# A change to a kernel

A Trainium2 kernel in raw Bass. Each change is traced through the code before it is run; then its result is given, and at the end why.

## The inputs

The reference program's inputs, by name, type and shape:

~~~text
L0_attn_hidden_states: float32 [2, 2048, 256]
L0_attn_wq: float32 [256, 1024]
L0_attn_wk: float32 [256, 1024]
L0_attn_wv: float32 [256, 1024]
L0_attn_wo: float32 [1024, 256]
L0_attn_rel_bias: float32 [32, 16]
L0_ffn_gate_w: float32 [8, 256]
L0_ffn_gate_b: float32 [8]
L0_ffn_expert_w: float32 [8, 256, 256]
L0_ffn_expert_b: float32 [8, 256]
~~~

## The kernel

This version passes the check below.

~~~python
import numpy as np
import concourse.bass as bass
from concourse import mybir
from contextlib import ExitStack
B, S, D = 2, 2048, 256
H, DK = 16, 64
PAIRS = H // 2
BUCKETS = 32
E = 8
KT = D // 128
TT = S // 128
QC = 512
CHUNKS = S // QC
QT = QC // 128
BAND = 3 * 128
EPS = 1e-5
M_UNIT = 256.0
STEPS = B * CHUNKS * TT
BAND_STEPS = [3, 5, 8, 10, 13, 15]
BUCKET_FROM = [0, 1, 2, 3, 4, 5, 6, 7, 8, 12, 16, 23, 32, 46, 64, 91]
MAX_ROW = 96
W_UNIT = 64.0
def key_tiles(c):
    near = [j for j in range(QT * c - 1, QT * c + QT + 1) if 0 <= j < TT]
    order = [j for j in range(TT) if j not in near]
    for n, j in enumerate(near):
        order.insert(BAND_STEPS[n], j)
    return order
def band_span(c, j):
    lo, hi = max(128 * (j - 1), QC * c), min(128 * (j + 2), QC * (c + 1))
    return (lo - QC * c, hi - QC * c, lo - 128 * (j - 1)) if lo < hi else None
def pre_span(i, kc):
    lo, hi = max(128 * (i - 1), 512 * kc), min(128 * (i + 2), 512 * (kc + 1))
    return (lo - 512 * kc, hi - 512 * kc, lo - 128 * (i - 1)) if lo < hi else None
PIECES = QT * 2 * 4
PER_STEP = PIECES // TT
AHEAD = 5
LAST_PRE = TT - 1 - AHEAD
DVE_TILES = [4, 5, 9, 13]
POOL_TILES = [n for n in range(TT) if n not in DVE_TILES]
PSUM_P = len(POOL_TILES) - 1
PSUM_V = len(DVE_TILES) - 1
RING = 4
SLOTS = B * CHUNKS
FILLS = 3 * 4
G_ALL = SLOTS * PAIRS
FF = E * KT
LN_STEPS = 2 * TT + 7
JOBS = {0: ("proj", 0), 2: ("den", 0), 4: ("y", 0), 5: ("y", 1), 6: ("y", 2), 7: ("y", 3), 8: ("proj", 1), 10: ("proj", 2),
        11: ("max", 0), 14: ("proj", 3)}
def piece_of(u):
    return u // 8, u // 2 % 4, u % 2
def jobs_of(g):
    out = []
    for s, (kind, n) in sorted(JOBS.items()):
        if kind == "proj":
            if g % CHUNKS == CHUNKS - 1:
                continue
            n += 4 * (g % CHUNKS)
        out.append((s, kind, n))
    return out
def shape_tables():
    rp = np.arange(-255, 256)
    bucket = np.array([max(n for n in range(16) if BUCKET_FROM[n] <= abs(r)) + 16 * (r > 0) for r in rp])
    hot = (np.arange(BUCKETS)[:, None] == bucket[None, :]).astype(np.float32)
    onehot = np.zeros((BUCKETS, 2, 512), np.float32)
    onehot[:, 0, :511] = hot[:, ::-1]
    onehot[:, 1, :511] = hot
    rows = np.zeros((32, 3, TT), np.float32)
    r, j = np.arange(32)[:, None], np.arange(TT)[None, :]
    rows[:, 0] = j - r // 2 >= 2
    rows[:, 1] = j == r // 2
    rows[:, 2, 0] = np.arange(32) % 2 == 0
    rows[:, 2, 1] = np.arange(32) % 2 == 1
    return onehot, rows, np.eye(128, dtype=np.float32)
def layer(nc, x, w_pairs, wo, rel_bias, gate_wT, gate_b, expert_wT, expert_bT, onehot, rows, eye, out, w_scratch, t_scratch):
    f32, f16 = mybir.dt.float32, mybir.dt.float16
    ACT, ALU, AX = mybir.ActivationFunctionType, mybir.AluOpType, mybir.AxisListType
    ctx = ExitStack()
    with ctx:
        def sb(name, shape, dt):
            return ctx.enter_context(nc.sbuf_tensor(name, shape, dt))
        def pb(name, shape, dt):
            return ctx.enter_context(nc.psum_tensor(name, shape, dt))
        def sem(name):
            return ctx.enter_context(nc.semaphore(name))
        xh = sb("xh", [128, KT, B * S], f16)
        xl = sb("xl", [128, KT, B * S], f16)
        y = sb("y", [128, B * TT, D], f32)
        qk = sb("qk", [128, 16 * S], f16)
        v = sb("v", [128, B, TT, 128], f32)
        prob = sb("prob", [128, RING, 2, QC], f32)
        accv = sb("accv", [128, 2, QC], f32)
        accp = sb("accp", [128, 2, QC], f32)
        o_raw = sb("o_raw", [128, 2, QC], f32)
        rden = sb("rden", [128, 2, QT], f32)
        t1 = sb("t1", [128, 2, BAND], f32)
        t2f = sb("t2f", [128, 2, BAND], f32)
        t2 = sb("t2", [128, 2, BAND], f16)
        w3 = sb("w3", [128, 3, KT, 128], f32)
        wh = sb("wh", [128, 3, KT, 128], f16)
        wl = sb("wl", [128, 3, KT, 128], f16)
        wo_p = [sb(f"wo_p{n}", [128, D], f32) for n in range(2)]
        ident = sb("ident", [128, 128], f32)
        ident16 = sb("ident16", [128, 128], f16)
        ones = sb("ones", [128, 128], f32)
        mpart = sb("mpart", [128, 2 * QT, 4], f32)
        mcol = sb("mcol", [128, 2 * QT], f32)
        mrow = sb("mrow", [2 * QT, 128], f16)
        rowc = sb("rowc", [96, 3, TT], f32)
        far = sb("far", [96, 6, H], f32)
        far16 = sb("far16", [96, H], f16)
        farv = sb("farv", [96, H + 2], f32)
        rb = sb("rb", [BUCKETS, 3, H], f32)
        stats = sb("stats", [128, TT, 6], f32)
        mv = sb("mv", [128, TT, 2], f32)
        var = sb("var", [128, TT], f32)
        std = sb("std", [128, TT], f32)
        rstd = sb("rstd", [128, TT], f32)
        newton = sb("newton", [128, TT], f32)
        psums = sb("psums", [128, KT, TT // 4], f32)
        pooled = sb("pooled", [128, KT], f32)
        gwT = sb("gwT", [128, KT, E], f32)
        eb = sb("eb", [128, FF], f32)
        g1 = sb("g1", [1, 8, E], f32)
        gate = sb("gate", [128, E], f32)
        def area(n, lo=0, hi=128):
            return qk[lo:hi, 2 * S * n:2 * S * (n + 1)]
        def by_query(n):
            return [area(n + b).rearrange("p (c h q) -> p c h q", c=CHUNKS, h=2) for b in range(B)]
        def by_key(n):
            return [area(n + b).rearrange("p (h s) -> p h s", h=2) for b in range(B)]
        q1 = by_query(0)
        q2 = by_query(2)
        k1 = by_key(4)
        k2 = by_key(6)
        xr = qk[:, 0:8 * S].bitcast(f32).rearrange("p (t d) -> p t d", d=D)
        ewh = area(4).rearrange("p (k n) -> p k n", k=KT)
        ewl = area(5).rearrange("p (k n) -> p k n", k=KT)
        xn = area(6).bitcast(f32).rearrange("p (r n) -> p r n", r=2)
        pflat = prob[:, :, :, :].rearrange("p r h q -> p (r h q)")
        ewf = pflat.rearrange("p (k n) -> p k n", k=KT)
        ge = prob[:, :, :, :].rearrange("p r h q -> p (r h) q")
        hot = pflat[0:BUCKETS, 0:1024].rearrange("p (n u) -> p n u", n=2)
        by_dist = pflat[0:H, 1024:2048].rearrange("p (n u) -> p n u", n=2)
        accf = [accv, accp]
        st = pb("st", [128, 4, 512], f32)
        pre = pb("pre", [128, 2, 512], f32)
        po = pb("po", [128, 512], f32)
        pm = pb("pm", [128, 512], f32)
        consts_in = sem("consts_in")
        rel_in = sem("rel_in")
        set_pool = sem("set_pool")
        set_v = sem("set_v")
        dist_ready = sem("dist_ready")
        dist_out = sem("dist_out")
        scratch_out = sem("scratch_out")
        tables_out = sem("tables_out")
        x_in = [sem(f"x_in{b}") for b in range(B)]
        xr_in = [sem(f"xr_in{b}") for b in range(B)]
        ew_in = sem("ew_in")
        ew_hi = sem("ew_hi")
        ew_lo = sem("ew_lo")
        w_in = sem("w_in")
        w_hi = sem("w_hi")
        w_lo = sem("w_lo")
        t1_in = sem("t1_in")
        t2_in = sem("t2_in")
        t2_cast = sem("t2_cast")
        fill = sem("fill")
        hi_a = sem("hi_a")
        lo_v = sem("lo_v")
        v_a = sem("v_a")
        far_set = sem("far_set")
        q_dup = sem("q_dup")
        k_dup = sem("k_dup")
        pre_ready = sem("pre_ready")
        pre_used = sem("pre_used")
        m_col = sem("m_col")
        m_tr = sem("m_tr")
        m_row = sem("m_row")
        m_in = sem("m_in")
        st_ready = sem("st_ready")
        band_in = sem("band_in")
        exp_done = sem("exp_done")
        pv_done = sem("pv_done")
        o_out = sem("o_out")
        sum_v = sem("sum_v")
        sum_p = sem("sum_p")
        joined = sem("joined")
        den_ready = sem("den_ready")
        den_out = sem("den_out")
        wo_in = [sem("wo_in0"), sem("wo_in1")]
        y_ready = sem("y_ready")
        y_add = sem("y_add")
        y_zero = sem("y_zero")
        lnv = sem("lnv")
        ln_add = sem("ln_add")
        ln_sq = sem("ln_sq")
        xn_ready = sem("xn_ready")
        tr_ready = sem("tr_ready")
        xh_a = sem("xh_a")
        xl_v = sem("xl_v")
        res = sem("res")
        gv = sem("gv")
        g_log = sem("g_log")
        g_exp = sem("g_exp")
        g_bc = sem("g_bc")
        gate_set = sem("gate_set")
        ff_ready = sem("ff_ready")
        gelu_done = sem("gelu_done")
        ff_acc = sem("ff_acc")
        ft_ready = sem("ft_ready")
        ft_out = sem("ft_out")
        out_done = sem("out_done")
        block = ctx.enter_context(nc.Block())
        NBAND = sum(band_span(c, j) is not None for c in range(CHUNKS) for j in range(TT)) * B
        GROUPS = TT // 4
        def step_of(n):
            g, s = divmod(n % STEPS, TT)
            return g, s, key_tiles(g % CHUNKS)[s]
        def band_of(n):
            g, s, j = step_of(n)
            return band_span(g % CHUNKS, j)
        def sums_before(i, n):
            g, s = divmod(n, TT)
            mine = DVE_TILES if s in DVE_TILES else POOL_TILES
            return (i * SLOTS + g + 1) * (len(mine) - 1) + max(mine.index(s), 1)
        def pieces_of(g, s):
            return [(1 + (s + AHEAD) // TT, PER_STEP * ((s + AHEAD) % TT) + n) for n in range(PER_STEP)]
        @block.sync
        def _(sp):
            for b in range(B):
                sp.dma_start(y[:, TT * b:TT * b + TT, :], x[b, :, :].rearrange("(t p) d -> p t d", p=128)).then_inc(x_in[b], 16)
            sp.dma_start(ident[:, :], eye).then_inc(consts_in, 16)
            sp.dma_start(hot, onehot).then_inc(consts_in, 16)
            sp.dma_start(rowc[64:96, :, :], rows).then_inc(consts_in, 16)
            sp.dma_start(rb[:, 0, :], rel_bias).then_inc(rel_in, 16)
            sp.dma_start(rb[:, 1, :], rel_bias[15:16, :].broadcast_to((BUCKETS, H))).then_inc(rel_in, 16)
            sp.dma_start(far[64:96, 0, :], rel_bias[31:32, :].broadcast_to((32, H))).then_inc(rel_in, 16)
            sp.dma_start(far[64:96, 1, :], rel_bias[15:16, :].broadcast_to((32, H))).then_inc(rel_in, 16)
            sp.dma_start(w3[:, :, :, :].rearrange("p n k c -> p (n k c)"), w_pairs[0, :, :]).then_inc(w_in, 16)
            sp.dma_start(gwT[:, :, :], gate_wT.rearrange("(k p) e -> p k e", p=128)).then_inc(consts_in, 16)
            sp.dma_start(eb[:, :], expert_bT).then_inc(consts_in, 16)
            sp.dma_start(g1[0:1, 0, :], gate_b).then_inc(consts_in, 16)
            sp.wait_ge(dist_out, 2)
            sp.dma_start(w_scratch, by_dist).then_inc(scratch_out, 16)
            sp.wait_ge(scratch_out, 16)
            for n in range(2):
                for to, heads in ((0, H), (H, 2)):
                    src = w_scratch[:, n, 127:127 + BAND]
                    src = bass.AP(src.tensor, src.offset, [[1024, heads], [-1, 128], [1, BAND]])
                    sp.dma_start(t_scratch[n, to:to + heads, :, :], src).then_inc(tables_out, 16)
            sp.wait_ge(tables_out, 64)
            sp.dma_start(t2f[:, :, :], t_scratch[1, 0:2, :, :].rearrange("h p u -> p h u")).then_inc(t2_in, 16)
            def duplicates(count, b):
                sp.wait_ge(hi_a, count * 16 + 8)
                sp.dma_start(q2[b][0:64, :, :, :], q1[b][0:64, :, :, :]).then_inc(q_dup, 16)
                sp.wait_ge(hi_a, count * 16 + 16)
                sp.dma_start(k2[b][64:128, :, :], k1[b][0:64, :, :]).then_inc(k_dup, 16)
            def max_in(G, g):
                sp.wait_ge(m_row, G + 1)
                sp.dma_start(q1[g // CHUNKS][MAX_ROW:MAX_ROW + 1, g % CHUNKS, :, :].rearrange("p h (t q) -> p (h t) q", q=128),
                             mrow[:, :]).then_inc(m_in, 16)
            duplicates(0, 0)
            max_in(0, 0)
            with sp.Fori(0, PAIRS) as i:
                sp.wait_ge(band_in, i * NBAND + 1)
                sp.dma_start(t1[:, :, :], t_scratch[0, bass.ds(2 * i, 2), :, :].rearrange("h p u -> p h u")).then_inc(t1_in, 16)
                sp.wait_ge(w_lo, i + 1)
                sp.wait_ge(w_hi, i + 1)
                sp.dma_start(w3[:, :, :, :].rearrange("p n k c -> p (n k c)"),
                             w_pairs[bass.ds(i + 1, 1), :, :].rearrange("a p n -> p (a n)")).then_inc(w_in, 16)
                sp.wait_ge(t2_cast, i + 1)
                sp.dma_start(t2f[:, :, :], t_scratch[1, bass.ds(2 * i + 2, 2), :, :].rearrange("h p u -> p h u")).then_inc(t2_in, 16)
                for g in range(SLOTS):
                    if g < 2:
                        sp.wait_ge(y_ready, (i * SLOTS + g) * QT + 1)
                        sp.dma_start(wo_p[g][:, :], wo[bass.ds(i * 128, 128), :]).then_inc(wo_in[g], 16)
                    if g % CHUNKS == 2:
                        duplicates(i * B + g // CHUNKS + 1, 1 - g // CHUNKS)
                    max_in(i * SLOTS + g + 1, (g + 1) % SLOTS)
            sp.wait_ge(y_ready, QT * G_ALL + 1)
            sp.wait_ge(exp_done, STEPS * PAIRS + 4)
            sp.wait_ge(pv_done, STEPS * PAIRS + RING)
            sp.wait_ge(sum_v, (G_ALL + 1) * PSUM_V)
            sp.wait_ge(sum_p, (G_ALL + 1) * PSUM_P)
            sp.wait_ge(q_dup, 16 * (B * PAIRS + 1))
            sp.wait_ge(m_in, 16 * (G_ALL + 1))
            for b in range(B):
                sp.dma_start(xr[:, TT * b:TT * b + TT, :], x[b, :, :].rearrange("(t p) d -> p t d", p=128)).then_inc(xr_in[b], 16)
                if b == 0:
                    sp.dma_start(ewf, expert_wT.rearrange("(k p) n -> p k n", p=128)).then_inc(ew_in, 16)
            for b in range(B):
                sp.wait_ge(res, (2 * b + 2) * TT)
                sp.dma_start(out[b, :, :].rearrange("(t p) d -> p t d", p=128), xr[:, TT * b:TT * b + TT, :]).then_inc(out_done, 16)
            sp.wait_ge(out_done, 16 * B)
        @block.gpsimd
        def _(pool):
            nc.gpsimd.memset(ones[:, :], 1.0).then_inc(set_pool, 1)
            nc.gpsimd.memset(wo_p[1][:, :], 0.0).then_inc(set_pool, 1)
            pool.nop().then_inc(sum_p, PSUM_P)
            with pool.Fori(0, PAIRS) as i:
                for n in range(STEPS):
                    g, s, _ = step_of(n)
                    G = i * SLOTS + g
                    if s in POOL_TILES[1:]:
                        k = POOL_TILES.index(s)
                        pool.wait_ge(exp_done, i * STEPS + n + 3)
                        if k == 1:
                            pool.wait_ge(joined, G + 1)
                            a, d = prob[:, POOL_TILES[0] % RING, :, :], prob[:, s % RING, :, :]
                        else:
                            pool.wait_ge(sum_p, (G + 1) * PSUM_P + k - 1)
                            a, d = accp[:, :, :], prob[:, s % RING, :, :]
                        nc.gpsimd.tensor_tensor(accp[:, :, :], a, d, ALU.add).then_inc(sum_p, 1)
                    if s == TT - 1:
                        pool.wait_ge(sum_p, (G + 2) * PSUM_P)
                        pool.wait_ge(sum_v, (G + 2) * PSUM_V)
                        nc.gpsimd.tensor_tensor(accv[:, :, :], accv[:, :, :], accp[:, :, :], ALU.add).then_inc(joined, 1)
        @block.tensor
        def _(pe):
            def transposes(k):
                for g in range(GROUPS):
                    n = k * GROUPS + g
                    pe.wait_ge(xn_ready, n + 1)
                    if n >= 2:
                        pe.wait_ge(xh_a, KT * (n - 1))
                        pe.wait_ge(xl_v, KT * (n - 1))
                    for a in range(KT):
                        for t in range(4):
                            last = nc.tensor.transpose(st[:, 2 * (g % 2) + a, 128 * t:128 * t + 128],
                                                       xn[:, g % 2, D * t + 128 * a:D * t + 128 * a + 128], ident[:, :])
                    last.then_inc(tr_ready, 1)
            def project(b, f, bank):
                if f < 8:
                    cols = slice(S * b + QC * (f % 4), S * b + QC * (f % 4) + QC)
                    terms = [(w[:, f // 4, k, :], t[:, k, cols]) for k in range(KT) for w, t in ((wh, xh), (wl, xh), (wh, xl))]
                    for n, (w, t) in enumerate(terms):
                        last = nc.tensor.matmul(bank, w, t, start=(n == 0), stop=(n == len(terms) - 1))
                else:
                    for t in range(4):
                        at = S * b + 128 * (4 * (f - 8) + t)
                        terms = [(t_[:, k, at:at + 128], w[:, 2, k, :]) for k in range(KT) for w, t_ in ((wh, xh), (wl, xh), (wh, xl))]
                        for n, (t_, w) in enumerate(terms):
                            last = nc.tensor.matmul(bank[:, 128 * t:128 * t + 128], t_, w, start=(n == 0), stop=(n == len(terms) - 1))
                last.then_inc(fill, 1)
            def scores_wait(i, n):
                g, s, j = step_of(n)
                b, c = divmod(g, CHUNKS)
                G = i * SLOTS + n // TT
                if s == 0:
                    pe.wait_ge(m_in, (G + 1) * 16)
                    if c == 0:
                        P = i * B + n // (CHUNKS * TT)
                        pe.wait_ge(q_dup, P * 16 + 16)
                        pe.wait_ge(k_dup, P * 16 + 16)
                        pe.wait_ge(lo_v, P * 16 + 16)
                pe.wait_ge(exp_done, i * STEPS + n + 1)
            def scores_head(n, h):
                g, s, j = step_of(n)
                b, c = divmod(g, CHUNKS)
                o = st[:, 2 * (n % 2) + h, :]
                nc.tensor.matmul(o, k1[b][0:MAX_ROW + 1, h, 128 * j:128 * j + 128], q1[b][0:MAX_ROW + 1, c, h, :],
                                 start=True, stop=False)
                last = nc.tensor.matmul(o, k2[b][:, h, 128 * j:128 * j + 128], q2[b][:, c, h, :], start=False, stop=True)
                if h == 1:
                    last.then_inc(st_ready, 1)
            def piece(G, g, u):
                b, c = divmod(g, CHUNKS)
                t, kc, h = piece_of(u)
                pe.wait_ge(pre_used, G * PIECES + u + 1)
                o = pre[:, u % 2, :]
                span = pre_span(QT * c + t, kc)
                last = nc.tensor.matmul(o, q1[b][0:MAX_ROW, c, h, 128 * t:128 * t + 128],
                                        k1[b][0:MAX_ROW, h, 512 * kc:512 * kc + 512], start=True, stop=span is None)
                if span:
                    lo, hi, at = span
                    last = nc.tensor.matmul(o[:, lo:hi], ident16[:, :], t2[:, h, at:at + hi - lo], start=False, stop=True)
                last.then_inc(pre_ready, 1)
            def maxima(G):
                pe.wait_ge(m_col, G + 1)
                nc.tensor.transpose(pm[0:2 * QT, 0:128], mcol[:, :], ident[:, :]).then_inc(m_tr, 1)
            def values(i, n):
                g, s, j = step_of(n)
                pe.wait_ge(exp_done, i * STEPS + n + 3)
                if s == 0:
                    pe.wait_ge(o_out, 2 * (i * SLOTS + g) + 2)
                    if g % CHUNKS == 0:
                        pe.wait_ge(v_a, (i * B + g // CHUNKS) * 4 + 4)
                for h in range(2):
                    last = nc.tensor.matmul(po[64 * h:64 * h + 64, :], v[:, g // CHUNKS, j, 64 * h:64 * h + 64],
                                            prob[:, n % RING, h, :], start=(s == 0), stop=(s == TT - 1))
                last.then_inc(pv_done, 1)
            def denominators(G):
                pe.wait_ge(joined, G + 1)
                for h in range(2):
                    for t in range(QT):
                        last = nc.tensor.matmul(pm[:, QT * h + t:QT * h + t + 1], accv[:, h, 128 * t:128 * t + 128], ones[:, 0:1],
                                                start=True, stop=True)
                last.then_inc(den_ready, 1)
            def output(G, t, w, loads):
                if t == 0:
                    pe.wait_ge(o_out, 2 * G + 2)
                    if w == 1:
                        pe.wait_ge(set_pool, 2)
                    if loads is not None:
                        pe.wait_ge(wo_in[w], 16 * loads)
                for h in range(2):
                    last = nc.tensor.matmul(pm[:, D * h:D * h + D], o_raw[:, h, 128 * t:128 * t + 128], wo_p[w][:, :],
                                            start=True, stop=True)
                last.then_inc(y_ready, 1)
            def bank_left(i, g, job):
                s, kind, n = job
                G = i * SLOTS + g
                if kind == "den":
                    pe.wait_ge(den_out, G + 1)
                elif kind == "y":
                    pe.wait_ge(y_add, (G * QT + n + 1) * 2 + 2)
                elif kind == "max":
                    pe.wait_ge(m_row, G + 2)
                elif n < 8:
                    pe.wait_ge(lo_v, (i * B + g // CHUNKS + 1) * 16 + 2 * n + 2)
                else:
                    pe.wait_ge(v_a, (i * B + g // CHUNKS + 1) * 4 + n - 7)
            pe.nop().then_inc(pv_done, RING)
            pe.nop().then_inc(y_ready, 1)
            pe.wait_ge(consts_in, 16 * 6)
            pe.wait_ge(set_v, 1)
            for n in range(2):
                nc.tensor.matmul(pre[0:H, n, :], rb[:, 2, :], hot[:, n, :], start=True, stop=True).then_inc(dist_ready, 1)
            for b in range(B):
                transposes(b)
            pe.wait_ge(w_hi, 1)
            pe.wait_ge(w_lo, 1)
            pe.wait_ge(xh_a, B * KT * GROUPS)
            pe.wait_ge(xl_v, B * KT * GROUPS)
            for f in range(FILLS):
                if f >= 4:
                    if f < 12:
                        pe.wait_ge(lo_v, 2 * min(f - 3, 8))
                project(0, f, st[:, f % 4, :])
            pe.wait_ge(far_set, 2)
            pe.wait_ge(t2_cast, 1)
            pe.wait_ge(dist_out, 2)
            for u in range(PIECES):
                piece(0, 0, u)
            maxima(0)
            pe.wait_ge(v_a, 4)
            for n in range(2):
                scores_wait(0, n)
                for h in range(2):
                    scores_head(n, h)
            for u in range(PER_STEP * AHEAD):
                piece(1, 1, u)
            pe.wait_ge(set_pool, 2)
            with pe.Fori(0, PAIRS) as i:
                before = (SLOTS - 1, jobs_of(SLOTS - 1)[-1])
                for n in range(STEPS):
                    g, s, _ = step_of(n)
                    G = i * SLOTS + g
                    scores_wait(i, n + 2)
                    for h, (ahead, u) in enumerate(pieces_of(g, s)):
                        to = g + ahead
                        scores_head(n + 2, h)
                        if u == 0 and to % CHUNKS == 0:
                            pe.wait_ge(far_set, (i * B + g // CHUNKS + 1) * 2 + 2)
                            pe.wait_ge(hi_a, (i * B + g // CHUNKS + 1) * 16 + 16)
                            if to == SLOTS:
                                pe.wait_ge(t2_cast, i + 2)
                        piece(i * SLOTS + to, to % SLOTS, u)
                    if n % 2 == 0:
                        continue
                    values(i, n - 1)
                    values(i, n)
                    for at, kind, k in jobs_of(g):
                        if at not in (s - 1, s):
                            continue
                        if before[0] > g:
                            bank_left(i - 1, *before) if before[1][1] != "max" else pe.wait_ge(m_row, G + 1)
                        else:
                            bank_left(i, *before)
                        before = (g, (at, kind, k))
                        if kind == "proj":
                            if k == 0 and g == CHUNKS:
                                pe.wait_ge(w_hi, i + 2)
                                pe.wait_ge(w_lo, i + 2)
                            project(1 - g // CHUNKS, k, pm[:, :])
                        elif kind == "den":
                            denominators(G)
                        elif kind == "y":
                            output(G, k, 0 if g else 1, (i + 1) if g else None)
                        else:
                            maxima(G + 1)
            pe.wait_ge(m_row, G_ALL + 1)
            denominators(G_ALL)
            pe.wait_ge(den_out, G_ALL + 1)
            pe.wait_ge(wo_in[1], 16 * PAIRS)
            for t in range(QT):
                if t:
                    pe.wait_ge(y_add, (G_ALL * QT + t) * 2 + 2)
                output(G_ALL, t, 1, None)
            pe.wait_ge(y_add, (G_ALL + 1) * QT * 2 + 2)
            def back(b, t):
                n = b * CHUNKS + t
                pe.wait_ge(ff_acc, (n + 1) * FF)
                if n:
                    pe.wait_ge(ft_out, n)
                for a in range(4):
                    for k in range(KT):
                        last = nc.tensor.transpose(pre[:, a // 2, D * (a % 2) + 128 * k:D * (a % 2) + 128 * k + 128],
                                                   accf[t % 2][:, k, 128 * a:128 * a + 128], ident[:, :])
                last.then_inc(ft_ready, 1)
            for b in range(B):
                if b:
                    pe.wait_ge(gelu_done, CHUNKS * FF * b)
                transposes(B + b)
                pe.wait_ge(gv, b * 11 + 2)
                for k in range(KT):
                    last = nc.tensor.matmul(pm[0:1, 0:E], pooled[:, k:k + 1], gwT[:, k, :], start=(k == 0), stop=(k == KT - 1))
                last.then_inc(g_log, 1)
                pe.wait_ge(gv, b * 11 + 11)
                nc.tensor.matmul(pm[:, 0:E], ones[0:1, :], g1[0:1, 7, :], start=True, stop=True).then_inc(g_bc, 1)
                pe.wait_ge(ew_hi, 1)
                pe.wait_ge(ew_lo, 1)
                pe.wait_ge(xh_a, (B + b + 1) * KT * GROUPS)
                pe.wait_ge(xl_v, (B + b + 1) * KT * GROUPS)
                for t in range(CHUNKS):
                    for m in range(FF):
                        n = (b * CHUNKS + t) * FF + m
                        if n >= 4:
                            pe.wait_ge(gelu_done, n - 3)
                        cols = slice(S * b + QC * t, S * b + QC * t + QC)
                        terms = [(w[:, k, 128 * m:128 * m + 128], a[:, k, cols]) for k in range(KT)
                                 for w, a in ((ewh, xh), (ewl, xh), (ewh, xl))]
                        for r, (w, a) in enumerate(terms):
                            last = nc.tensor.matmul(st[:, n % 4, :], w, a, start=(r == 0), stop=(r == len(terms) - 1))
                        last.then_inc(ff_ready, 1)
                    if t:
                        back(b, t - 1)
                back(b, CHUNKS - 1)
        @block.scalar
        def _(act):
            def ln_sqrt(k):
                act.wait_ge(ln_add, k + 1)
                nc.scalar.activation(std[:, :], var[:, :], ACT.Sqrt).then_inc(ln_sq, 1)
            def high_tokens(k):
                for g in range(GROUPS):
                    act.wait_ge(tr_ready, k * GROUPS + g + 1)
                    for a in range(KT):
                        at = S * (k % B) + 512 * g
                        act.activation(xh[:, a, at:at + 512], st[:, 2 * (g % 2) + a, :], ACT.Copy,
                                       accum_out=psums[:, a, g:g + 1]).then_inc(xh_a, 1)
            def split_weights(k):
                act.wait_ge(w_in, 16 * (k + 1))
                nc.scalar.activation(wh[:, :, :, :], w3[:, :, :, :], ACT.Copy, scale=W_UNIT).then_inc(w_hi, 1)
            def high(b, f, bank, P):
                act.wait_ge(fill, P * FILLS + f + 1)
                if f < 8:
                    t = f % 4
                    for h in range(2):
                        dst = q1[b][0:64, t, h, :] if f < 4 else k1[b][0:64, h, QC * t:QC * t + QC]
                        nc.scalar.activation(dst, bank[64 * h:64 * h + 64, :], ACT.Copy, scale=1.0 / W_UNIT).then_inc(hi_a, 1)
                else:
                    nc.scalar.activation(v[:, b, 4 * (f - 8):4 * (f - 8) + 4, :].rearrange("p t d -> p (t d)"), bank,
                                         ACT.Copy, scale=1.0 / W_UNIT).then_inc(v_a, 1)
            def cast_table(k):
                act.wait_ge(t2_in, 16 * (k + 1))
                nc.scalar.activation(t2[:, :, :], t2f[:, :, :], ACT.Copy).then_inc(t2_cast, 1)
            def max_row(G):
                act.wait_ge(m_tr, G + 1)
                nc.scalar.activation(mrow[:, :], pm[0:2 * QT, 0:128], ACT.Copy, scale=-1.0 / M_UNIT).then_inc(m_row, 1)
            def probs(i, n, bands):
                g, s, _ = step_of(n)
                if band_of(n):
                    bands += 1
                    act.wait_ge(band_in, i * NBAND + bands + 1)
                else:
                    act.wait_ge(st_ready, i * STEPS + n + 1)
                act.wait_ge(pv_done, i * STEPS + n + 1)
                was = n - RING
                act.wait_ge(sum_v if was % TT in DVE_TILES else sum_p, sums_before(i, was))
                nc.scalar.activation(prob[:, n % RING, :, :], st[:, 2 * (n % 2):2 * (n % 2) + 2, :], ACT.Exp).then_inc(exp_done, 1)
                return bands
            def out_of_psum(i, g):
                act.wait_ge(pv_done, i * STEPS + (g + 1) * TT + RING)
                act.wait_ge(y_ready, (i * SLOTS + g + 1) * QT + 1)
                for h in range(2):
                    nc.scalar.activation(o_raw[64 * h:64 * h + 64, h, :], po[64 * h:64 * h + 64, :], ACT.Copy).then_inc(o_out, 1)
            act.wait_ge(dist_ready, 2)
            for n in range(2):
                nc.scalar.activation(by_dist[:, n, :], pre[0:H, n, :], ACT.Copy).then_inc(dist_out, 1)
            split_weights(0)
            for b in range(B):
                ln_sqrt(b)
                high_tokens(b)
            for f in range(FILLS):
                high(0, f, st[:, f % 4, :], 0)
                if f == 7:
                    cast_table(0)
            max_row(0)
            act.nop().then_inc(exp_done, 2)
            act.wait_ge(scratch_out, 16)
            for n in range(2):
                probs(0, n, 0)
            with act.Fori(0, PAIRS) as i:
                bands = 0
                for n in range(STEPS):
                    g, s, _ = step_of(n)
                    G = i * SLOTS + g
                    bands = probs(i, n + 2, bands)
                    if s == TT - 1:
                        out_of_psum(i, g)
                    if s == 0 and g == CHUNKS - 1:
                        split_weights(i + 1)
                    if s == LAST_PRE and g == SLOTS - 2:
                        act.wait_ge(pre_ready, (i + 1) * SLOTS * PIECES)
                        cast_table(i + 1)
                    for at, kind, k in jobs_of(g):
                        if at == s:
                            if kind == "proj":
                                high(1 - g // CHUNKS, k, pm[:, :], i * B + g // CHUNKS + 1)
                            elif kind == "max":
                                max_row(G + 1)
            act.wait_ge(ew_in, 16)
            nc.scalar.activation(ewh, ewf, ACT.Copy, scale=W_UNIT).then_inc(ew_hi, 1)
            for b in range(B):
                ln_sqrt(B + 3 * b)
                ln_sqrt(B + 3 * b + 1)
                high_tokens(B + b)
                act.wait_ge(gv, b * 11 + 6)
                nc.scalar.activation(g1[0:1, 5, :], g1[0:1, 1, :], ACT.Exp, bias=g1[0:1, 4, 0:1]).then_inc(g_exp, 1)
                if b == 0:
                    act.wait_ge(ew_lo, 1)
                for m in range(CHUNKS * FF):
                    n = b * CHUNKS * FF + m
                    act.wait_ge(ff_ready, n + 1)
                    if n >= 8:
                        act.wait_ge(ff_acc, n - 7)
                    nc.scalar.activation(ge[:, n % 8, :], st[:, n % 4, :], ACT.Gelu, bias=eb[:, m % FF:m % FF + 1],
                                         scale=1.0 / W_UNIT).then_inc(gelu_done, 1)
                ln_sqrt(B + 3 * b + 2)
        @block.vector
        def _(dve):
            def statistics(k, src, b):
                base = k * LN_STEPS
                for t in range(TT):
                    nc.vector.bn_stats(stats[:, t, :], src[:, TT * b + t, :]).then_inc(lnv, 1)
                dve.wait_ge(lnv, base + TT)
                for t in range(TT):
                    nc.vector.bn_aggr(mv[:, t, :], stats[:, t, :]).then_inc(lnv, 1)
                dve.wait_ge(lnv, base + 2 * TT)
                nc.vector.tensor_scalar(var[:, :], mv[:, :, 1], EPS, None, ALU.add).then_inc(ln_add, 1)
                dve.wait_ge(ln_sq, k + 1)
                nc.vector.reciprocal(rstd[:, :], std[:, :]).then_inc(lnv, 1)
                dve.wait_ge(lnv, base + 2 * TT + 1)
                nc.vector.tensor_tensor(newton[:, :], rstd[:, :], rstd[:, :], ALU.mult).then_inc(lnv, 1)
                dve.wait_ge(lnv, base + 2 * TT + 2)
                nc.vector.tensor_tensor(newton[:, :], newton[:, :], var[:, :], ALU.mult).then_inc(lnv, 1)
                dve.wait_ge(lnv, base + 2 * TT + 3)
                nc.vector.tensor_scalar(newton[:, :], newton[:, :], -0.5, 1.5, ALU.mult, ALU.add).then_inc(lnv, 1)
                dve.wait_ge(lnv, base + 2 * TT + 4)
                nc.vector.tensor_tensor(rstd[:, :], rstd[:, :], newton[:, :], ALU.mult).then_inc(lnv, 1)
                dve.wait_ge(lnv, base + 2 * TT + 5)
            def low_tokens(k, g):
                for a in range(KT):
                    n = (k * GROUPS + g) * KT + a
                    at = S * (k % B) + 512 * g
                    dve.wait_ge(xh_a, n + 1)
                    nc.vector.tensor_tensor(xl[:, a, at:at + 512], st[:, 2 * (g % 2) + a, :], xh[:, a, at:at + 512],
                                            ALU.subtract).then_inc(xl_v, 1)
            def normalise(k, ln, src, b):
                for g in range(GROUPS):
                    if k * GROUPS + g >= 2:
                        dve.wait_ge(tr_ready, k * GROUPS + g - 1)
                    for t in range(4):
                        a = 4 * g + t
                        last = nc.vector.tensor_scalar(xn[:, g % 2, D * t:D * t + D], src[:, TT * b + a, :], mv[:, a, 0:1],
                                                       rstd[:, a:a + 1], ALU.subtract, ALU.mult)
                    last.then_inc(xn_ready, 1)
                    if g:
                        low_tokens(k, g - 1)
                low_tokens(k, GROUPS - 1)
                dve.wait_ge(xn_ready, (k + 1) * GROUPS)
                nc.vector.memset(g1[0:1, 6, 0:1], 0.0).then_inc(lnv, 1)
                dve.wait_ge(lnv, ln * LN_STEPS + 2 * TT + 6)
                nc.vector.memset(g1[0:1, 6, 1:2], 0.0).then_inc(lnv, 1)
            def residual(ln, r, b):
                for t in range(TT):
                    a = TT * b + t
                    last = nc.vector.tensor_scalar(y[:, a, :], y[:, a, :], mv[:, t, 0:1], rstd[:, t:t + 1], ALU.subtract, ALU.mult)
                last.then_inc(lnv, 1)
                dve.wait_ge(lnv, ln * LN_STEPS + 2 * TT + 6)
                dve.wait_ge(xr_in[b], 16)
                for t in range(TT):
                    a = TT * b + t
                    nc.vector.tensor_tensor(xr[:, a, :], xr[:, a, :], y[:, a, :], ALU.add).then_inc(res, 1)
                dve.wait_ge(res, r * TT + TT)
                nc.vector.memset(g1[0:1, 6, 1:2], 0.0).then_inc(lnv, 1)
            def low_weights(k):
                dve.wait_ge(w_hi, k + 1)
                nc.vector.scalar_tensor_tensor(wl[:, :, :, :], w3[:, :, :, :], W_UNIT, wh[:, :, :, :],
                                               ALU.mult, ALU.subtract).then_inc(w_lo, 1)
            def far_rows(first, b):
                for h in range(2):
                    nc.vector.tensor_scalar(q1[b][64:96, :, h, :].rearrange("p c (t q) -> p c t q", q=128),
                                            rowc[64:96, 1, :].rearrange("p (c t) -> p c t", c=CHUNKS).unsqueeze(3).broadcast_to((32, CHUNKS, QT, 128)),
                                            farv[64:96, bass.ds(first + h, 1)], None, ALU.mult).then_inc(far_set, 1)
            def low(b, f, bank, P):
                t = f % 4
                for h in range(2):
                    dve.wait_ge(hi_a, P * 16 + 2 * f + h + 1)
                    hi = q1[b][0:64, t, h, :] if f < 4 else k1[b][0:64, h, QC * t:QC * t + QC]
                    lo = q2[b][64:128, t, h, :] if f < 4 else k2[b][0:64, h, QC * t:QC * t + QC]
                    nc.vector.scalar_tensor_tensor(lo, bank[64 * h:64 * h + 64, :], 1.0 / W_UNIT, hi,
                                                   ALU.mult, ALU.subtract).then_inc(lo_v, 1)
            def piece_max(G, u, first=False):
                t, kc, h = piece_of(u)
                if u == 0 and not first:
                    dve.wait_ge(m_col, G)
                dve.wait_ge(pre_ready, G * PIECES + u + 1)
                nc.vector.reduce_max(mpart[:, QT * h + t, kc:kc + 1], pre[:, u % 2, :], AX.X).then_inc(pre_used, 1)
                if u == PIECES - 1:
                    dve.wait_ge(pre_used, (G + 1) * PIECES + 2)
                    nc.vector.reduce_max(mcol[:, :], mpart[:, :, :], AX.X).then_inc(m_col, 1)
            def band(i, n, bands):
                span = band_of(n)
                if not span:
                    return bands
                lo, hi, at = span
                dve.wait_ge(st_ready, i * STEPS + n + 1)
                if bands == 0:
                    dve.wait_ge(t1_in, 16 * (i + 1))
                o = st[:, 2 * (n % 2):2 * (n % 2) + 2, lo:hi]
                nc.vector.tensor_tensor(o, o, t1[:, :, at:at + hi - lo], ALU.add).then_inc(band_in, 1)
                return bands + 1
            def add_probs(i, n):
                g, s, _ = step_of(n)
                G = i * SLOTS + g
                if s not in DVE_TILES[1:]:
                    return
                k = DVE_TILES.index(s)
                dve.wait_ge(exp_done, i * STEPS + n + 3)
                if k == 1:
                    dve.wait_ge(den_ready, G + 1)
                    a = prob[:, DVE_TILES[0] % RING, :, :]
                else:
                    dve.wait_ge(sum_v, (G + 1) * PSUM_V + k - 1)
                    a = accv[:, :, :]
                nc.vector.tensor_tensor(accv[:, :, :], a, prob[:, n % RING, :, :], ALU.add).then_inc(sum_v, 1)
            def invert(G):
                dve.wait_ge(den_ready, G + 1)
                nc.vector.reciprocal(rden[:, :, :].rearrange("p h t -> p (h t)"), pm[:, 0:2 * QT]).then_inc(den_out, 1)
                dve.wait_ge(den_out, G + 1)
            def add_output(G, g, t):
                at = ((g - 1) % SLOTS) * QT + t
                dve.wait_ge(y_ready, G * QT + t + 2)
                for h in range(2):
                    nc.vector.scalar_tensor_tensor(y[:, at, :], pm[:, D * h:D * h + D], rden[:, h, t:t + 1], y[:, at, :],
                                                   ALU.mult, ALU.add).then_inc(y_add, 1)
                    dve.wait_ge(y_add, (G * QT + t) * 2 + h + 3)
            dve.wait_ge(rel_in, 64)
            dve.wait_ge(consts_in, 16 * 6)
            nc.vector.tensor_tensor(rb[:, 2, :], rb[:, 0, :], rb[:, 1, :], ALU.subtract).then_inc(set_v, 1)
            nc.vector.tensor_tensor(far[64:96, 2, :], far[64:96, 0, :], far[64:96, 1, :], ALU.subtract).then_inc(set_v, 1)
            dve.wait_ge(set_v, 2)
            nc.vector.tensor_copy(far16[64:96, :], far[64:96, 2, :]).then_inc(set_v, 1)
            dve.wait_ge(set_v, 3)
            nc.vector.tensor_copy(far[64:96, 3, :], far16[64:96, :]).then_inc(set_v, 1)
            dve.wait_ge(set_v, 4)
            nc.vector.tensor_tensor(far[64:96, 4, :], far[64:96, 2, :], far[64:96, 3, :], ALU.subtract).then_inc(set_v, 1)
            dve.wait_ge(set_v, 5)
            nc.vector.tensor_scalar(far[64:96, 5, :], far[64:96, 3, :], rowc[64:96, 2, 0:1], None, ALU.mult).then_inc(set_v, 1)
            dve.wait_ge(set_v, 6)
            for to, heads in ((0, H), (H, 2)):
                nc.vector.scalar_tensor_tensor(farv[64:96, to:to + heads], far[64:96, 4, 0:heads], rowc[64:96, 2, 1:2],
                                               far[64:96, 5, 0:heads], ALU.mult, ALU.add).then_inc(set_v, 1)
            nc.vector.tensor_copy(ident16[:, :], ident[:, :]).then_inc(set_v, 1)
            low_weights(0)
            for b in range(B):
                dve.wait_ge(x_in[b], 16)
                statistics(b, y, b)
                normalise(b, b, y, b)
            for b in range(B):
                for h in range(2):
                    nc.vector.tensor_copy(k1[b][64:96, h, :].rearrange("p (t q) -> p t q", q=128),
                                          rowc[64:96, 0, :].unsqueeze(2).broadcast_to((32, TT, 128))).then_inc(set_v, 1)
                nc.vector.memset(k1[b][MAX_ROW:MAX_ROW + 1, :, :], M_UNIT).then_inc(set_v, 1)
            dve.wait_ge(set_v, 9 + 6)
            far_rows(0, 0)
            for f in range(8):
                low(0, f, st[:, f % 4, :], 0)
            dve.wait_ge(lnv, B * LN_STEPS)
            nc.vector.memset(y[:, :, :], 0.0).then_inc(y_zero, 1)
            dve.wait_ge(y_zero, 1)
            nc.vector.memset(accv[:, :, :], 1.0).then_inc(joined, 1)
            dve.nop().then_inc(sum_v, PSUM_V)
            nc.vector.memset(o_raw[:, :, :], 0.0).then_inc(o_out, 2)
            dve.nop().then_inc(y_add, 2)
            dve.nop().then_inc(pre_used, 2)
            dve.nop().then_inc(band_in, 1)
            for u in range(PIECES):
                piece_max(0, u, first=True)
            for u in range(PER_STEP * AHEAD):
                piece_max(1, u)
            with dve.Fori(0, PAIRS) as i:
                bands = 0
                for n in range(STEPS):
                    g, s, _ = step_of(n)
                    G = i * SLOTS + g
                    (ahead, u), (ahead2, u2) = pieces_of(g, s)
                    piece_max(G + ahead, u)
                    bands = band(i, n + 2, bands)
                    piece_max(G + ahead2, u2)
                    add_probs(i, n)
                    if s == 0 and g == CHUNKS - 1:
                        low_weights(i + 1)
                    for at, kind, k in jobs_of(g):
                        if at == s:
                            if kind == "proj":
                                if k == 0:
                                    dve.wait_ge(fill, (i * B + g // CHUNKS + 1) * FILLS + 1)
                                    far_rows(2 * i + 2 * (g // CHUNKS), 1 - g // CHUNKS)
                                if k < 8:
                                    low(1 - g // CHUNKS, k, pm[:, :], i * B + g // CHUNKS + 1)
                            elif kind == "den":
                                invert(G)
                            elif kind == "y":
                                add_output(G, g, k)
            invert(G_ALL)
            for t in range(QT):
                add_output(G_ALL, 0, t)
            dve.wait_ge(ew_hi, 1)
            nc.vector.scalar_tensor_tensor(ewl, ewf, W_UNIT, ewh, ALU.mult, ALU.subtract).then_inc(ew_lo, 1)
            dve.wait_ge(y_add, (G_ALL + 1) * QT * 2 + 2)
            for b in range(B):
                statistics(B + 3 * b, y, b)
                residual(B + 3 * b, 2 * b, b)
                statistics(B + 3 * b + 1, xr, b)
                normalise(B + b, B + 3 * b + 1, xr, b)
                dve.wait_ge(xh_a, (B + b + 1) * KT * GROUPS)
                for k in range(KT):
                    nc.vector.reduce_sum(pooled[:, k:k + 1], psums[:, k, :], AX.X).then_inc(gv, 1)
                dve.wait_ge(g_log, b + 1)
                nc.vector.scalar_tensor_tensor(g1[0:1, 1, :], pm[0:1, 0:E], 1.0 / S, g1[0:1, 0, :], ALU.mult, ALU.add).then_inc(gv, 1)
                dve.wait_ge(gv, b * 11 + 3)
                nc.vector.tensor_copy(g1[0:1, 3, :], g1[0:1, 1, :]).then_inc(gv, 1)
                nc.vector.max(g1[0:1, 2, :], g1[0:1, 1, :]).then_inc(gv, 1)
                dve.wait_ge(gv, b * 11 + 5)
                nc.vector.tensor_scalar(g1[0:1, 4, 0:1], g1[0:1, 2, 0:1], -1.0, None, ALU.mult).then_inc(gv, 1)
                nc.vector.tensor_scalar(g1[0:1, 3, :], g1[0:1, 1, :], g1[0:1, 2, 1:2], None, ALU.is_ge).then_inc(gv, 1)
                dve.wait_ge(gv, b * 11 + 7)
                dve.wait_ge(g_exp, b + 1)
                nc.vector.tensor_tensor(g1[0:1, 5, :], g1[0:1, 5, :], g1[0:1, 3, :], ALU.mult).then_inc(gv, 1)
                dve.wait_ge(gv, b * 11 + 8)
                nc.vector.reduce_sum(g1[0:1, 4, 1:2], g1[0:1, 5, :], AX.X).then_inc(gv, 1)
                dve.wait_ge(gv, b * 11 + 9)
                nc.vector.reciprocal(g1[0:1, 4, 2:3], g1[0:1, 4, 1:2]).then_inc(gv, 1)
                dve.wait_ge(gv, b * 11 + 10)
                nc.vector.tensor_scalar(g1[0:1, 7, :], g1[0:1, 5, :], g1[0:1, 4, 2:3], None, ALU.mult).then_inc(gv, 1)
                dve.wait_ge(g_bc, b + 1)
                nc.vector.tensor_copy(gate[:, :], pm[:, 0:E]).then_inc(gate_set, 1)
                dve.wait_ge(gate_set, b + 1)
                def ft_copy(t):
                    dve.wait_ge(ft_ready, b * CHUNKS + t + 1)
                    nc.vector.tensor_copy(y[:, TT * b + 4 * t:TT * b + 4 * t + 4, :].rearrange("p a d -> p (a d)"),
                                          pre[:, :, :].rearrange("p a n -> p (a n)")).then_inc(ft_out, 1)
                for m in range(CHUNKS * FF):
                    t, e, o = m // FF, m // KT % E, m % KT
                    n = b * CHUNKS * FF + m
                    dve.wait_ge(gelu_done, n + 1)
                    if e:
                        dve.wait_ge(ff_acc, n - KT + 1)
                        nc.vector.scalar_tensor_tensor(accf[t % 2][:, o, :], ge[:, n % 8, :], gate[:, e:e + 1], accf[t % 2][:, o, :],
                                                       ALU.mult, ALU.add).then_inc(ff_acc, 1)
                    else:
                        if b * CHUNKS + t >= 2:
                            dve.wait_ge(ft_ready, b * CHUNKS + t - 1)
                        nc.vector.tensor_scalar(accf[t % 2][:, o, :], ge[:, n % 8, :], gate[:, e:e + 1], None, ALU.mult).then_inc(ff_acc, 1)
                    if t and m % FF == FF - 1:
                        ft_copy(t - 1)
                ft_copy(CHUNKS - 1)
                dve.wait_ge(ft_out, b * CHUNKS + CHUNKS)
                statistics(B + 3 * b + 2, y, b)
                residual(B + 3 * b + 2, 2 * b + 1, b)
def kernel(L0_attn_hidden_states, L0_attn_wq, L0_attn_wk, L0_attn_wv, L0_attn_wo, L0_attn_rel_bias,
           L0_ffn_gate_w, L0_ffn_gate_b, L0_ffn_expert_w, L0_ffn_expert_b):
    import concourse.bacc as bacc
    from concourse.bass_utils import run_bass_kernel_spmd
    c = np.ascontiguousarray
    onehot, rows, eye = shape_tables()
    ew, eb = np.asarray(L0_ffn_expert_w), np.asarray(L0_ffn_expert_b)
    w = np.stack([np.asarray(a).reshape(KT, 128, PAIRS, 128) for a in (L0_attn_wq, L0_attn_wk, L0_attn_wv)])
    w = w.transpose(3, 2, 0, 1, 4).reshape(PAIRS, 128, 3 * KT * 128)
    arrays = {
        "x": c(L0_attn_hidden_states), "w_pairs": c(np.concatenate([w, w[:1]])),
        "wo": c(L0_attn_wo), "rel_bias": c(L0_attn_rel_bias),
        "gate_wT": c(np.asarray(L0_ffn_gate_w).T), "gate_b": c(np.asarray(L0_ffn_gate_b).reshape(1, E)),
        "expert_wT": c(ew.reshape(E * D, D).T), "expert_bT": c(eb.reshape(FF, 128).T),
        "onehot": onehot, "rows": rows, "eye": eye,
    }
    nc = bacc.Bacc("TRN2", target_bir_lowering=False, num_devices=1)
    aps = [nc.dram_tensor(n, a.shape, mybir.dt.from_np(a.dtype), kind="ExternalInput").ap() for n, a in arrays.items()]
    out = nc.dram_tensor("out", (B, S, D), mybir.dt.float32, kind="ExternalOutput").ap()
    tables = nc.dram_tensor("t_scratch", (2, H + 2, 128, BAND), mybir.dt.float32, kind="Internal").ap()
    scratch = nc.dram_tensor("w_scratch", (H, 2, 512), mybir.dt.float32, kind="Internal").ap()
    layer(nc, *aps, out, scratch, tables)
    r = run_bass_kernel_spmd(nc, [arrays], core_ids=[0])
    return r.results[0]["out"]
~~~

## The check

Each version is built for the chip and then run in the instruction-level simulator with its race detector on. The run must end, and the outputs must be finite and agree with the reference within bounds. A version can fail by a data race, a semaphore race, a deadlock, NaN or inf, wrong values, a read of memory that it has not written, or a refusal by the build. The simulator fills memory that was never written with NaN and refuses most reads of bytes that still belong to an earlier tile.

## Change 1, to the kernel above

~~~diff
--- before.py
+++ after.py
@@ -378,6 +378,14 @@
                     lo, hi, at = span
                     last = nc.tensor.matmul(o[:, lo:hi], ident16[:, :], t2[:, h, at:at + hi - lo], start=False, stop=True)
                 last.then_inc(pre_ready, 1)
+            def piece_ahead(i, g, ahead, u):
+                to = g + ahead
+                if u == 0 and to % CHUNKS == 0:
+                    pe.wait_ge(far_set, (i * B + g // CHUNKS + 1) * 2 + 2)
+                    pe.wait_ge(hi_a, (i * B + g // CHUNKS + 1) * 16 + 16)
+                    if to == SLOTS:
+                        pe.wait_ge(t2_cast, i + 2)
+                piece(i * SLOTS + to, to % SLOTS, u)
             def maxima(G):
                 pe.wait_ge(m_col, G + 1)
                 nc.tensor.transpose(pm[0:2 * QT, 0:128], mcol[:, :], ident[:, :]).then_inc(m_tr, 1)
@@ -461,18 +469,15 @@
                     G = i * SLOTS + g
                     scores_wait(i, n + 2)
                     for h, (ahead, u) in enumerate(pieces_of(g, s)):
-                        to = g + ahead
                         scores_head(n + 2, h)
-                        if u == 0 and to % CHUNKS == 0:
-                            pe.wait_ge(far_set, (i * B + g // CHUNKS + 1) * 2 + 2)
-                            pe.wait_ge(hi_a, (i * B + g // CHUNKS + 1) * 16 + 16)
-                            if to == SLOTS:
-                                pe.wait_ge(t2_cast, i + 2)
-                        piece(i * SLOTS + to, to % SLOTS, u)
+                        if n % 2 == 0:
+                            piece_ahead(i, g, ahead, u)
                     if n % 2 == 0:
                         continue
                     values(i, n - 1)
                     values(i, n)
+                    for ahead, u in pieces_of(g, s):
+                        piece_ahead(i, g, ahead, u)
                     for at, kind, k in jobs_of(g):
                         if at not in (s - 1, s):
                             continue
@@ -809,14 +814,20 @@
                     g, s, _ = step_of(n)
                     G = i * SLOTS + g
                     (ahead, u), (ahead2, u2) = pieces_of(g, s)
+                    if n % 2 == 0:
+                        piece_max(G + ahead, u)
+                        bands = band(i, n + 2, bands)
+                        piece_max(G + ahead2, u2)
+                        add_probs(i, n)
+                        continue
+                    bands = band(i, n + 2, bands)
+                    add_probs(i, n)
                     piece_max(G + ahead, u)
-                    bands = band(i, n + 2, bands)
                     piece_max(G + ahead2, u2)
-                    add_probs(i, n)
-                    if s == 0 and g == CHUNKS - 1:
+                    if s == 1 and g == CHUNKS - 1:
                         low_weights(i + 1)
                     for at, kind, k in jobs_of(g):
-                        if at == s:
+                        if at in (s - 1, s):
                             if kind == "proj":
                                 if k == 0:
                                     dve.wait_ge(fill, (i * B + g // CHUNKS + 1) * FILLS + 1)
~~~

### Trace

1. Hunks in order.
 - PE: `piece_ahead` gathers the `far_set`, `hi_a` and `t2_cast` waits and the `piece` call (`pre` banks `u % 2`, `pre_used`, `pre_ready`).
 - PE loop: even n keeps head, piece, head, piece. Odd n does both heads, `values(n-1)`, `values(n)`, both pieces, then jobs.
 - DVE loop: even n does max, band, max, add, then `continue`. Odd n does band, add, max, max, then `low_weights` at `s == 1`, then jobs for `at in (s - 1, s)`.
 - ACT, Pool and SP are unchanged. No buffer, shape or operand changes.

2. Are any pieces lost or reordered? Each step still issues both entries of `pieces_of`: on even n in the head loop, on odd n after the values. u rises in order on PE and on DVE. Trip n=0: s=0, u=10,11, ahead 1. n=1: u=12,13. At s=10: u=30,31. At s=11: u=0,1, ahead 2. Slot 7, s=15: u=8,9 of the next slot but one. The final `pre_ready` and `pre_used` counts match the old ones.

3. Do the two `pre` banks stay safe? `piece` waits `pre_used >= G*PIECES+u+1`. With the 2 from the nop, max u-2 has finished by then. In step 1, u=12 needs max 10 and u=13 needs max 11, both from DVE step 0. `piece_max` waits on `pre_ready` of its own u. Safe.

4. Can odd-step PE and DVE block each other? PE step 1: `scores_wait(3)` needs `exp_done` 4, which is probs(1), since probs(m) brings the count to m+3. Then come heads(3) and values(0), values(1), which need 4 at most. DVE step 1 does band(3), needing `st_ready` of heads(3), which are issued before the values. Then PE issues u=12,13 and DVE reduces them. Nothing earlier on PE needs DVE step 1's maxima.

5. ACT still handles a job when `at == s`, on even steps too. Could it wait for PE work that needs ACT's next probs? At s=0 ACT runs probs(2), then `high` waits for `fill`. PE projects at the end of step 1. That needs probs(1) (done), DVE maxima 10 and 11 (step 0), and `bank_left` of the previous slot, `m_row` G+1 (done at step 11 of that slot). No probs(3) is needed. The same holds for s=8, 10 and 14: PE step s+1 needs only probs(s+1), produced in ACT step s-1.

6. DVE now meets job 0 in step 1, after maxima 12,13. PE issues those pieces before `project`. `far_rows` waits `fill`, and `low` waits `hi_a` from ACT step 0. ACT needs nothing from DVE between `fill` and `hi_a`. At the next job, PE step 3, `bank_left` waits `lo_v` for job 0, which DVE gives in step 1.

7. Steps with two jobs.
 - Step 5: PE pieces(5), output 0, wait `y_add`, output 1. DVE band(7), add(5), maxima(5), `add_output` 0, then 1. DVE reaches the first add with only pieces(5) behind it, so `y_add` arrives.
 - Step 7 is alike for y2, y3.
 - Step 11: PE pieces, project 2, wait `lo_v`, `maxima(G+1)`. DVE band(13), maxima, `low`. ACT does `high` in step 10, then probs(13) needing band(13), which DVE runs first in step 11, then `max_row`. `maxima` needs `m_col` G+2, given in DVE step 10 after u=31.

8. Is the denominator chain intact? PE runs `denominators(G)` in step 3 after `joined` G+1. DVE inverts in step 3, and PE's first y job waits `den_out` in step 5. `add_probs(5)` waits `den_ready` G+1, already given by step 3, so the overwrite of `accv` follows PE's read. probs(8) in ACT step 6 needs the sum covering tile 4, made by add(5), which now comes even earlier in DVE step 5. Tiles 9 and 13: probs(13) needs the sum from DVE step 9, and probs(17) needs the one from DVE step 13. All precede.

9. Values against `po`. At slot start, values(s=0) run in step 1 and wait `o_out >= 2G+2`. ACT evacuates at s=15 after `pv_done` of values(15), which PE runs in step 15 before that step's pieces. `y_ready` there dates from step 7. ACT's probs(17) comes first and needs heads(17), also ahead of the values. Closed by `pe.wait_ge(o_out, ...)`.

10. `t2` and the helper waits. `cast_table` at slot 6, s=10 waits `pre_ready` (i+1)*256. Pieces 30,31 of slot 7 are issued by PE in that even step, needing DVE maxima of step 9. DVE step 9's job there is proj 9, which needs no `low`. At s=11 PE waits `t2_cast` i+2 after values(10), values(11), whose probs are long done; ACT casts before its `high` for job 10, so PE proceeds. `far_set` for the new batch comes from slots 0 or 4, and `hi_a` from slots 0-1 or 4-5, all before slots 2 or 6.

11. `low_weights` moved to s=1 of slot 3. It waits `w_hi` i+2, set by ACT's `split_weights` at s=0. ACT had waited `fill` for projection 11 in slot 2, so PE has finished reading `wh` and `wl`; matmuls complete in program order by the Trainium skill's TensorE page. Slot 3 has no projection. PE waits `w_lo` i+2 at slot 4. Its condition sits past the `continue`, and s=1 is odd, so it runs once per pair.

12. Are the odd-step jobs complete on DVE? `JOBS` keys 0,2,4,5,6,7,8,10,11,14 map to steps 1,3,5,5,7,7,9,11,11,15. Each is visited once: an odd s picks s-1 and s. The order matches PE's.

13. Batch reuse. `low`, `far_rows` and `high` write `q1`, `q2`, `k1`, `k2` of the other batch only after a `fill` that PE issues behind every old read: scores of slot 7 end at its step 13, its pieces end in slot 6. Delaying DVE's writes by one step leaves SP's and PE's waits intact, since scores of the new batch wait `lo_v` P*16+16, met at latest by job 14 of slot 1 or 5.

14. Same-engine DVE hazards. `accv` adds keep `sum_v` waits and `mcol` keeps its `pre_used` wait. `mcol` rewritten at s=10 follows maxima of the previous slot through `pre_ready` of later pieces. `rden` is rewritten in step 3 after `y_add` waits of step 7. Band writes to `st` come after `st_ready`, ACT reads after `band_in`, and the next heads wait `exp_done`.

15. Weighing. No count, increment or wait target changed; only positions moved, consistently on PE and DVE. The riskiest spot is ACT's even-step `high` waiting for a `project` now behind values and pieces. It closes because `pe.wait_ge(pre_used, G * PIECES + u + 1)` asks only for maxima of the preceding even step. The forecast is that the version passes.

Verdict before the run: it passes the check (chance of passing: 94 in 100).

### Result

The version failed with a data race.

~~~text
RaceCondition: Single-core race (core 0)
WRITE(qk) without proper synchronization with prior op READ(qk) which is PE instruction #12562, but this WRITE is only synchronized with PE instructions through #12561. The current op is SDMA packets on HWDGE queue of SP (qSPDynamicHW) engines 0,1,2,3,4,5,6,7,8,9,10,11,12,13,14,15 (#158 on engine 0).
Prior Instruction I-4595 :  PE Matmult wait:S[pre_used]>=R[PE_tmp_4592] out=[dt.float32@pre_set:[[1024, 128], [1, 512]]] in=[dt.float16@qk_set+16384:[[32768, 96], [1, 512]], dt.float16@qk_set+1152:[[32768, 96], [1, 128]]] start_tensor_calc=True stop_tensor_calc=True tile_size=(128, 128) tile_position=(0, 0)  update:S[pre_ready]++1
Current Instruction I-201 :  SP DMACopy wait:S[m_in]>=1040 out=[dt.float32@qk_set:[[16384, 128], [256, 16], [1, 256]]] in=[dt.float32@x_set:[[256, 128], [32768, 16], [1, 256]]] queue=qSPDynamicHW mode=Copy oob_is_err=True cce_op=AluOpType.bypass single_packet=False ant_dge_precooked=True  update:S[xr_in0]+=16
Prior Instruction Traceback:
  File
~~~

## Trying a fix

The write is the first residual load, `xr_in0`, into `xr`, which overlays `q1` and `q2`. The read, PE #12562, uses `pre` bank 0, `qk` at 1152 and `k1` at 16384: piece u=8 of next slot 1. In the last step, n=127, change 1 puts `piece_ahead` behind `values(i, n)`. SP's last covering PE signal is `pv_done` STEPS*PAIRS+RING, raised by those values, #12561. It used to cover the pieces issued earlier; now u=8 and u=9 follow it. The other waits, `m_in` 1040 included, do not cover them either. SP needs their completion: PIECES + PER_STEP*AHEAD + 2*STEPS*PAIRS = 32 + 10 + 2048 = 2090 increments of `pre_ready`. One wait there keeps the new order, and through `ew_in` it also covers ACT's overwrite of `k1` by `ewh`.

~~~diff
--- before.py
+++ after.py
@@ -284,4 +284,5 @@
             sp.wait_ge(exp_done, STEPS * PAIRS + 4)
             sp.wait_ge(pv_done, STEPS * PAIRS + RING)
+            sp.wait_ge(pre_ready, (G_ALL + 1) * PIECES + PER_STEP * AHEAD)
             sp.wait_ge(sum_v, (G_ALL + 1) * PSUM_V)
             sp.wait_ge(sum_p, (G_ALL + 1) * PSUM_P)
~~~

(G_ALL+1)*PIECES is 2080, plus 10 gives 2090, exactly the final count, so neither u=8 nor u=9 can still be reading `qk` when SP loads `xr`. Those pieces need only maxima 6 and 7 from DVE step 126, and nothing SP does after the wait, so no cycle arises. Inside the loop, refills of `q1` and `k1` wait for `fill`, which PE raises behind the pieces. A second hidden race among the moved DVE jobs remains the main risk, a small one. Chance of passing: 93 in 100.

The patched version passed the check.

The run confirms that the count of 2090 is reached and that no race is left in the simulator; the patched version was not run on a chip. The patch cures the fault and keeps every moved line. It gives up only the overlap of SP's closing loads with PE's last two pieces, `u` = 8 and 9. Moving just these pieces back ahead of the last values would also restore the old cover, but no run tested that.

## Why change 1 failed

The deciding rule is that a semaphore covers only the work up to its increment. Before the change both pieces stood ahead of `values(i, n)`, and the Trainium skill's TensorE page has matmuls complete in program order, so `pv_done` covered them.

On a chip nothing would rule the overlap out, but these maxima are never reduced into `mcol`, so by the code the output should not change (not run).

The trace in hindsight. Step 13 went wrong. It examined reuse of `q1` and `k1` only by the next batch, behind `fill`, and declared SP's waits "intact". No step visited SP's tail after its loop.

Step 9 even recorded that values(15) run "before that step's pieces", and step 2 listed u=8, 9 for s=15. Putting these beside `sp.wait_ge(pv_done, STEPS * PAIRS + RING)` and the alias `xr = qk[:, 0:8 * S]` would have shown two reads without a wait.

Step 15 is false in its reasoning: moving a read past an increment changes what that increment guarantees, even when every count stays the same.

The conclusions of the deadlock and `pre` bank checks in steps 3 to 8 hold on a recount, but step 5 names the wrong wait for four of the six slots that have a projection at s=0. `bank_left` of the previous slot is `m_row` G+1 only at slots 0 and 4. At slots 1, 2, 5 and 6 the job before is the projection at s=14 of the previous slot, number 3 or 7, so PE waits for `lo_v`, given by DVE in its step 15. That does not need the new slot's probs(3), so no deadlock follows. In slots 2 and 6 the `lo_v` waits that steps 6 and 7 describe are `v_a` waits, given by ACT, and they close as well.

To carry over. When reads or writes are moved behind an instruction that increments a semaphore, check what every waiter on that semaphore goes on to touch, in the loop and after it, under every name that the memory has. Where it conflicts with a moved access and no other wait covers that access, add a wait or keep the old order.
